# A change to a kernel

A Trainium2 kernel in raw Bass. Each change is traced through the code before it is run; then its result is given, and at the end why.

## The inputs

From the reference program:

~~~python
kernel_name = 'mk_xattn_ffn_d4_seqx_r8_3bca26'
~~~

The reference program's inputs, by name, type and shape:

~~~text
x: float32 [8, 128, 512]
ctx_4096: float32 [8, 128, 512]
mask_1x1xSxS2_ff0: float32 [1, 1, 128, 128]
L0_xattn_Wq: float32 [512, 512]
L0_xattn_Wk: float32 [512, 128]
L0_xattn_Wv: float32 [512, 128]
L0_xattn_Wo: float32 [512, 512]
L0_ffn_c1_w: float32 [16, 512]
L0_ffn_c2_w: float32 [1792, 16]
L0_ffn_w1: float32 [1792, 512]
L0_ffn_w2t: float32 [1792, 512]
L1_xattn_Wq: float32 [1536, 512]
L1_xattn_Wk: float32 [384, 512]
L1_xattn_Wv: float32 [384, 512]
L1_xattn_Wo: float32 [512, 1536]
L1_ffn_W: float32 [512, 512]
L1_ffn_b: float32 [512]
L1_ffn_lora_A: float32 [512, 16]
L1_ffn_lora_B: float32 [16, 512]
L2_xattn_Wq: float32 [4096, 512]
L2_xattn_Wk: float32 [1024, 512]
L2_xattn_Wv: float32 [1024, 512]
L2_xattn_Wo: float32 [512, 4096]
L2_xattn_q_norm_w: float32 [128]
L2_xattn_k_norm_w: float32 [128]
L2_ffn_weight: float32 [512, 512]
L3_ffn_w1: int32 [5504, 64]
L3_ffn_s1: float32 [11008]
L3_ffn_w2: int32 [5504, 64]
L3_ffn_s2: float32 [11008]
L3_ffn_w3: int32 [5504, 64]
L3_ffn_s3: float32 [11008]
~~~

## The kernel

This version passes the check below. Parts that the changes do not touch are left out, as marked.

~~~python
from contextlib import ExitStack
import concourse.bass as bass
from concourse import mybir
F32, F16, BF16, I32 = mybir.dt.float32, mybir.dt.float16, mybir.dt.bfloat16, mybir.dt.int32
ALU, ACT, AX = mybir.AluOpType, mybir.ActivationFunctionType, mybir.AxisListType
P = 128
B = 8
DIM = 512
KT = DIM // P
EPS = 1e-5
WS = 64.0
STAGES, START = 8, 0
class Steps:
    def __init__(self, sem, names):
        self.sem, self.place, self.n = sem, {k: i + 1 for i, k in enumerate(names)}, len(names)
    def count(self, name, turn=0):
        return turn * self.n + self.place[name]
class Banks:
# ... lines 19 to 27 left out
    def filled(self, use):
        return self.filled_sems[self.slot[use]]
    def freed(self, use):
        return self.freed_sems[self.slot[use]]
    def n_free(self, use, turn=0):
        return turn * self.per[self.slot[use]] + self.nth[use] + 1
    def n_filled(self, use, turn=0):
        return turn * self.per[self.slot[use]] + self.nth[use] + 1
    def n_drained(self, use, turn=0):
        return turn * self.per[self.slot[use]] + self.nth[use] + 2
def pair_matmul(pe, out, left, right, start, stop):
    (lh, ll), (rh, rl) = left, right
    pe.matmul(out, lh, rh, start=start, stop=False)
    pe.matmul(out, lh, rl, start=False, stop=False)
    return pe.matmul(out, ll, rh, start=False, stop=stop)
class Kernel:
    def __init__(self, nc, ctx):
        self.nc, self.ctx = nc, ctx
        sb = lambda name, shape, dt: ctx.enter_context(nc.sbuf_tensor(name, shape, dt))
        self.x = sb("x_state", [P, B, DIM], F32)
        self.xn_hi, self.xn_lo = (sb(n, [P, KT, B * P], F16) for n in ("xn_hi", "xn_lo"))
        self.ctx_hi, self.ctx_lo = (sb(n, [P, KT, B * P], F16) for n in ("ctx_hi", "ctx_lo"))
# ... lines 50 to 55 stand in the diff
        self.in_use.append(self.nc.alloc_semaphore(name=name))
        return self.in_use[-1]
    def end_stage(self):
        self.nc.clear_and_free_semaphores(self.in_use)
        self.nc.all_engine_barrier()
        self.in_use = []
def load_and_turn_context(K, x_in, ctx_in):
    nc = K.nc
    with ExitStack() as c:
        cn = c.enter_context(nc.sbuf_tensor("ctx_nat", [P, B, DIM], F32))
        x_in_done, ctx_in_done = K.sem("x_in"), K.sem("ctx_in")
        const_done = K.sem("const")
        uses = list(range(B))
        ring = Banks(K, "cT", K.bank, uses)
        hi_done = Steps(K.sem("ctx_hi_done"), uses)
        with nc.Block() as block:
            @block.sync
            def _(sp):
                sp.dma_start(cn[:, :, :], ctx_in.rearrange("b s d -> s b d")).then_inc(ctx_in_done, 16)
                sp.dma_start(K.x[:, :, :], x_in.rearrange("b s d -> s b d")).then_inc(x_in_done, 16)
                sp.wait_ge(x_in_done, 16)
            @block.gpsimd
            def _(pool):
# ... lines 79 to 85 stand in the diff
            def _(pe):
# ... lines 87 to 93 stand in the diff
                        t = pe.transpose(ring[b][:, k * P:(k + 1) * P], cn[:, b, k * P:(k + 1) * P], K.ident[:, :])
                    t.then_inc(ring.filled(b), 1)
            @block.scalar
            def _(act):
                for b in uses:
                    act.wait_ge(ring.filled(b), ring.n_filled(b))
                    act.activation(K.ctx_hi[:, :, b * P:(b + 1) * P],
                                                  ring[b][:, :].rearrange("p (k t) -> p k t", k=KT), ACT.Copy).then_inc(hi_done.sem, 1)
            @block.vector
            def _(dve):
                for b in uses:
                    dve.wait_ge(hi_done.sem, hi_done.count(b))
                    dve.wait_ge(ring.filled(b), ring.n_filled(b))
                    dve.tensor_tensor(K.ctx_lo[:, :, b * P:(b + 1) * P],
                                                ring[b][:, :].rearrange("p (k t) -> p k t", k=KT),
                                                K.ctx_hi[:, :, b * P:(b + 1) * P], ALU.subtract).then_inc(ring.freed(b), 1)
def layer_norm(K, name, keep=None, turned=True):
    nc = K.nc
    with ExitStack() as c:
        sb = lambda n, shape, dt: c.enter_context(nc.sbuf_tensor(f"{name}_{n}", shape, dt))
        stats, mv, rstd = sb("stats", [P, B, 6], F32), sb("mv", [P, B, 2], F32), sb("rstd", [P, B], F32)
        xn = keep if keep is not None else sb("xn", [P, B, DIM], F32)
        uses = list(range(B))
        ring = Banks(K, f"{name}_b", K.bank, uses)
        stats_done, rstd_done = K.sem(f"{name}_stats"), K.sem(f"{name}_rstd")
        xn_done = Steps(K.sem(f"{name}_xn_done"), uses)
        hi_done = Steps(K.sem(f"{name}_hi"), uses)
        with nc.Block() as block:
            @block.vector
            def _(dve):
# ... lines 124 to 129 left out
                for b in range(B):
                    dve.tensor_scalar(xn[:, b, :], K.x[:, b, :], mv[:, b, 0:1], rstd[:, b:b + 1],
                                                     ALU.subtract, ALU.mult).then_inc(xn_done.sem, 1)
                for b in range(B if turned else 0):
                    dve.wait_ge(hi_done.sem, hi_done.count(b))
                    dve.wait_ge(ring.filled(b), ring.n_filled(b))
                    dve.tensor_tensor(K.xn_lo[:, :, b * P:(b + 1) * P],
                                                ring[b][:, :].rearrange("p (k t) -> p k t", k=KT),
                                                K.xn_hi[:, :, b * P:(b + 1) * P], ALU.subtract).then_inc(ring.freed(b), 1)
            @block.gpsimd
            def _(pool):
# ... lines 141 to 143 left out
                pool.tensor_tensor(rstd[:, :], rstd[:, :], K.half[:, 0:B], ALU.pow).then_inc(rstd_done, 1)
# ... lines 145 to 160 left out
class Attention:
    def __init__(self, name, groups, heads, dim, blocks, rows, per_unit, key_tiles, value_dim, units, banks, plan):
        self.name, self.groups, self.heads, self.dim = name, groups, heads, dim
        self.blocks, self.rows = blocks, rows
        self.per_unit, self.units = per_unit, units
        self.key_tiles, self.value_dim = key_tiles, value_dim
        self.banks, self.plan = banks, plan
        self.packed = name == "a0"
        self.normed = name == "a2"
WQ, WO = [("wq", i) for i in range(KT)], [("wo", i) for i in range(KT)]
A0 = Attention("a0", 4, 8, 16, 1, 128, 4, 1, 32, 2, dict(made=1, s=2, ot=1, pt=2, o=1, y=1), {
    4: ["wq", "wk", "wv"], 5: [("k", 0)], 6: [("q", 0, 0)], 7: [("v", 0)],
    0: [("k", 1)], 1: [("q", 0, 1)], 2: [("v", 1)], 3: ["wo"]})
A1 = Attention("a1", 4, 4, 96, 4, 96, 2, 2, 96, 2, dict(made=2, s=2, pt=2, o=1, y=1), {
    4: ["wk", "wv"] + WQ, 5: [("k", 0), ("k", 2), ("q", 0, 0)], 6: [("q", 1, 0), ("q", 2, 0), ("v", 0)],
# ... lines 176 to 182 stand in the diff
    3: WO})
def attention(K, A, wq, wk, wv, wo, mask=None, qw=None, kw=None):
    nc, N, G, R, D = K.nc, A.name, A.groups, A.rows, A.dim
    T = B * P
    scale = float(D) ** -0.5
    nt = A.key_tiles * B
    lag_turn, lag_mix, lag_out, lag_add = 1, 2, 3, 4
    heads_of = lambda j: range(j * A.per_unit, (j + 1) * A.per_unit)
    is_turn = lambda g, n: isinstance(g, int) and g == n
    with ExitStack() as c:
        sb = lambda n, shape, dt: c.enter_context(nc.sbuf_tensor(f"{N}_{n}", shape, dt))
        pair = lambda n, shape: (sb(n + "_hi", shape, F16), sb(n + "_lo", shape, F16))
        sem = lambda n: K.sem(f"{N}_{n}")
        if A.packed:
            nq, nk, nv = (sb(n, [P, KT, w], F32) for n, w in (("nq", P), ("nk", A.value_dim), ("nv", A.value_dim)))
            no = sb("no", [P, 1, DIM], F32)
            spread = sb("spread", [P, A.heads, P], F16)
            kb = [pair(f"kb{i}", [P, A.heads, P]) for i in range(2)]
            o_nat = sb("o_nat", [P, P], F32)
        else:
            nq = sb("nq", [R, A.blocks, DIM], F32)
            nk, nv = sb("nk", [R, DIM], F32), sb("nv", [R, DIM], F32)
            no = sb("no", [P, KT, A.blocks * R], F32)
        wq_p, wk_p = pair("wq", [P, KT, A.blocks * R]), pair("wk", [P, KT, R])
        wv_p, wo_p = pair("wv", [P, KT, A.value_dim]), pair("wo", [R, A.blocks, DIM])
        q_p, k_p, v_p = pair("q", [R, A.blocks, T]), pair("k", [R, nt * P]), pair("v", [P, nt, A.value_dim])
# ... lines 209 to 216 stand in the diff
            mk = sb("mask", [P, P], F32)
            masked = [sb(f"masked{i}", [P, A.heads, P], F32) for i in range(2)]
            square = [sb(f"square{i}", [P, 512], F32) for i in range(A.blocks)]
            k_ss, k_r = sb("k_ss", [P, B], F32), sb("k_r", [P, B], F32)
            q_r = sb("q_r", [P, 2, A.heads * 4], F32)
            kn = sb("kn", [P, B, P], F32)
            wcol, wqk = sb("wcol", [P, 2], F32), sb("wqk", [P, 1], F32)
        per_v = 4
        made = [use for i in (4, 5, 6, 7, 0, 1, 2, 3) for use in A.plan[i]]
        prep = [use for use in made if use[0] == "w" or use[0] in ("wq", "wo")]
        banked = [use for use in made if not (A.packed and use in prep)]
        last_of = lambda kinds, half: [use for i in range(4) for use in A.plan[4 - 4 * half + i] if use[0] in kinds][-1]
        free_banks = iter(K.bank)
        take = lambda name, uses: Banks(K, f"{N}_{name}", [next(free_banks) for _ in range(A.banks[name])], uses)
        units = [(b, j) for b in range(B) for j in range(A.units)]
        ring, s_bank, pt_bank = take("made", banked), take("s", units), take("pt", units)
        o_bank, y_bank = take("o", list(range(B))), take("y", list(range(B)))
        every_bank = [ring, s_bank, pt_bank, o_bank, y_bank]
        if A.packed:
            ot_bank = take("ot", list(range(B)))
            every_bank.append(ot_bank)
        qkv_in, wo_in = sem("qkv_in"), sem("wo_in")
# ... lines 239 to 245 stand in the diff
        if A.packed:
            lo_done = Steps(sem("lo_done"), prep)
            kb_done, spread_done = Steps(sem("kb_done"), list(range(B))), sem("spread_done")
        if A.normed:
            col_in, wqk_done = sem("col_in"), sem("wqk_done")
            halves = [0, 1]
            ss_done, ks_done = Steps(sem("ss_done"), halves), Steps(sem("ks_done"), halves)
            rk_done, rq_done = Steps(sem("rk_done"), halves), Steps(sem("rq_done"), halves)
            sq_done = Steps(sem("sq_done"), [use for use in made if use[0] == "q"])
        def planned(g, i):
            if i >= B or i >= 4 and is_turn(g, G - 1):
                return []
            return [(g if i < 4 else g + 1, use) for use in A.plan[i]]
        def lagged(g, i, lag):
            b = i - lag
            if b >= B or b < 0 and is_turn(g, 0):
                return []
            return [(g, b)] if b >= 0 else [(g - 1, b + B)]
# ... lines 264 to 278 left out
        def views(use):
# ... lines 280 to 296 left out
            if A.key_tiles == 1:
                return ([t[:, i * 512:(i + 1) * 512] for t in k_p], ring[use][0:R, :],
                        wqk[:, 0:1] if A.normed else scale / WS)
# ... lines 300 to 310 left out
        with nc.Block() as block:
            @block.sync
            def _(sp):
# ... lines 314 to 333 left out
                if A.normed:
# ... lines 335 to 349 left out
            def _(pe):
# ... lines 351 to 357 left out
                def weights_ready(g, use):
                    if A.packed:
                        pe.wait_ge(lo_done.sem, lo_done.count(use, g))
                    else:
                        pe.wait_ge(ring.freed(use), ring.n_drained(use, g))
# ... lines 363 to 391 left out
                def turned_keys(g, use):
                    pe.wait_ge(ring.freed(("kn", use[1])), ring.n_drained(("kn", use[1]), g))
# ... lines 394 to 419 left out
                makers = {"w": turned_weight, "wq": turned_weight, "wo": turned_weight, "kn": keys_by_row,
                          "k": turned_keys if A.normed else keys, "v": values, "q": queries, "ssq": sum_squares}
# ... lines 422 to 425 left out
                def scores(g, b):
                    if b % 4 == 0:
                        done = last_of(("q", "k"), b // 4)
                        pe.wait_ge(ring.freed(done), ring.n_drained(done, g))
                    if A.packed:
                        pe.wait_ge(kb_done.sem, kb_done.count(b, g))
                    for j in range(A.units):
                        pe.wait_ge(s_bank.freed((b, j)), s_bank.n_free((b, j), g))
                        out = s_bank[(b, j)]
# ... lines 435 to 444 left out
                        m.then_inc(s_bank.filled((b, j)), 1)
                def turn_probs(g, b):
                    for j in range(A.units):
                        pe.wait_ge(normal_done.sem, normal_done.count((b, j), g))
                        pe.wait_ge(pt_bank.freed((b, j)), pt_bank.n_free((b, j), g))
                        for n in range(4):
                            t, h = divmod(n, A.per_unit)
                            src = h * A.key_tiles + t
                            m = pe.transpose(pt_bank[(b, j)][:, n * P:(n + 1) * P],
                                             normal[b % 2][:, j, src * P:(src + 1) * P], K.ident[:, :])
                        m.then_inc(pt_bank.filled((b, j)), 1)
                def mix_values(g, b):
                    per = per_v // A.key_tiles
                    if b % per == 0:
                        pe.wait_ge(ring.freed(("v", b // per)), ring.n_drained(("v", b // per), g))
                    pe.wait_ge(o_bank.freed(b), o_bank.n_free(b, g))
                    for j in range(A.units):
                        pe.wait_ge(pt_bank.freed((b, j)), pt_bank.n_drained((b, j), g))
                        if A.packed:
                            for n in range(4):
                                h = 4 * j + n
                                left = tuple(p[:, j, n * P:(n + 1) * P] for p in pt_p[b % 2])
                                right = tuple(p[:, b, 16 * j:16 * j + 16] for p in v_p)
                                m = pair_matmul(pe, o_bank[b][:, 16 * h:16 * h + 16], left, right, True, True)
                        else:
                            w = A.per_unit * P
                            for t in range(A.key_tiles):
                                left = tuple(p[:, b * A.key_tiles + t, :] for p in v_p)
                                right = tuple(p[:, j, t * w:(t + 1) * w] for p in pt_p[b % 2])
# ... lines 474 to 476 left out
                def turn_heads(g, b):
                    pe.wait_ge(o_bank.freed(b), o_bank.n_drained(b, g))
                    pe.wait_ge(ot_bank.freed(b), ot_bank.n_free(b, g))
                    pe.transpose(ot_bank[b][:, 0:P], o_nat[:, :], K.ident[:, :]).then_inc(ot_bank.filled(b), 1)
                def project_out(g, b):
# ... lines 482 to 484 left out
                    pe.wait_ge(banks.freed(b), banks.n_drained(b, g))
# ... lines 486 to 490 left out
                def step(g, i):
                    if i < B:
                        scores(g, i)
                    for t, b in lagged(g, i, lag_out) if A.packed else []:
                        turn_heads(t, b)
                    for t, b in lagged(g, i, lag_turn):
# ... lines 497 to 499 left out
                    for t, b in lagged(g, i, lag_out):
                        project_out(t, b)
                    for t, b in lagged(g, i, lag_mix):
# ... lines 503 to 508 left out
            def _(act):
# ... lines 510 to 522 left out
                def high(g, use):
# ... lines 524 to 532 left out
                    elif use[0] != "ssq":
# ... lines 534 to 537 left out
                        if A.normed and use[0] == "q":
                            act.activation(square[use[1]][:, :], ring[use][:, :], ACT.Square, scale=1.0 / WS).then_inc(sq_done.sem, 1)
                def exponentials(g, i):
                    act.wait_ge(max_done.sem, max_done.count(i, g))
                    for t, b in lagged(g, i, 2):
                        act.wait_ge(normal_done.sem, normal_done.count((b, A.units - 1), t))
                    for j in range(A.units):
                        w = A.key_tiles * P
                        for n, h in enumerate(heads_of(j)):
                            src = masked[i % 2][:, h, :] if A.normed else s_bank[(i, j)][:, n * w:(n + 1) * w]
                            m = act.activation(probs[i % 2][:, j, n * w:(n + 1) * w], src, ACT.Exp,
                                               bias=negmax[i % 2][:, h:h + 1],
                                               accum_out=total[i % 2][:, h:h + 1])
                        if not A.normed:
                            m.then_inc(s_bank.freed((i, j)), 1)
# ... lines 553 to 560 stand in the diff
                    for t, b in lagged(g, i, lag_turn):
# ... lines 562 to 567 stand in the diff
                        act.wait_ge(o_bank.filled(b), o_bank.n_filled(b, t))
                        if A.packed:
                            act.activation(o_nat[:, :], o_bank[b][:, 0:P], ACT.Copy).then_inc(o_bank.freed(b), 1)
                        else:
                            act.activation(o_p[0][:, :, :], o_view(b), ACT.Copy).then_inc(o_hi.sem, 1)
                if A.normed:
                    act.wait_ge(wqk_done, 1)
                for i in range(4, B):
                    for use in A.plan[i]:
                        high(0, use)
                all_turns(act, step)
            @block.vector
            def _(dve):
# ... lines 581 to 589 left out
                def low(g, use):
                    if use not in banked:
                        dve.wait_ge(hi_done.sem, hi_done.count(use, g))
                        for dst, nat in packed_weight(use):
                            m = dve.scalar_tensor_tensor(dst[1], nat, WS, dst[0], ALU.mult, ALU.subtract)
# ... lines 595 to 607 left out
                    else:
                        dst, src, factor = views(use)
                        dve.wait_ge(hi_done.sem, hi_done.count(use, g))
                        if A.normed and use[0] == "q":
                            dve.wait_ge(sq_done.sem, sq_done.count(use, g))
                        dve.wait_ge(ring.filled(use), ring.n_filled(use, g))
                        dve.scalar_tensor_tensor(dst[1], src, factor, dst[0], ALU.mult, ALU.subtract).then_inc(ring.freed(use), 1)
                def spread_keys(g, b):
                    if b % 4 == 0:
                        dve.wait_ge(ring.freed(("k", b // 4)), ring.n_drained(("k", b // 4), g))
                    for t, prev in lagged(g, b, 2):
                        dve.wait_ge(s_bank.filled((prev, 1)), s_bank.n_filled((prev, 1), t))
                    for half in range(2):
                        m = dve.tensor_tensor(kb[b % 2][half][:, :, :],
                                              k_p[half][:, b * P:(b + 1) * P].unsqueeze(1).to_broadcast([P, A.heads, P]),
# ... lines 623 to 628 stand in the diff
                            if i % 4 == 0:
                                dve.wait_ge(rq_done.sem, rq_done.count(i // 4, g))
                            for h in range(A.heads):
                                r = 4 * h + i % 4
                                m = dve.scalar_tensor_tensor(masked[i % 2][:, h, :], s_bank[(i, 0)][:, h * P:(h + 1) * P],
                                                             q_r[:, i // 4, r:r + 1], mk[:, :], ALU.mult, ALU.add)
                            m.then_inc(s_bank.freed((i, 0)), 1)
                            dve.wait_ge(s_bank.freed((i, 0)), s_bank.n_drained((i, 0), g))
                            m = dve.tensor_reduce(negmax[i % 2][:, :], masked[i % 2][:, :, :], AX.X, ALU.max, negate=True)
                        else:
                            m = dve.tensor_reduce(negmax[i % 2][:, j * A.per_unit:(j + 1) * A.per_unit],
                                                  s_bank[(i, j)][:, :].rearrange("p (h n) -> p h n", h=A.per_unit),
                                                  AX.X, ALU.max, negate=True)
                    m.then_inc(max_done.sem, 1)
# ... lines 643 to 671 stand in the diff
                        spread_keys(g + 1, 0)
                    for t, b in lagged(g, i, lag_mix) if not A.packed else []:
                        dve.wait_ge(o_hi.sem, o_hi.count(b, t))
                        dve.wait_ge(o_bank.filled(b), o_bank.n_filled(b, t))
                        dve.tensor_tensor(o_p[1][:, :, :], o_view(b), o_p[0][:, :, :], ALU.subtract).then_inc(o_bank.freed(b), 1)
                if A.normed:
                    dve.wait_ge(col_in, 48)
                    dve.tensor_scalar(wqk[:, :], wcol[:, 0:1], wcol[:, 1:2], scale, ALU.mult, ALU.mult).then_inc(wqk_done, 1)
                    dve.wait_ge(wqk_done, 1)
                for i in range(4, B):
                    for use in A.plan[i]:
                        low(0, use)
                if A.packed:
                    dve.wait_ge(spread_done, 3)
                    spread_keys(0, 0)
                all_turns(dve, step)
            @block.gpsimd
            def _(pool):
                def root(g, use):
                    half = use[1]
                    if use[0] == "kn":
                        r = k_r[:, 4 * half:4 * half + 4]
                        pool.wait_ge(ks_done.sem, ks_done.count(half, g))
                        pool.tensor_tensor(r, r, K.half[:, 0:4], ALU.pow).then_inc(rk_done.sem, 1)
                    if use[0] == "ssq":
                        r = q_r[:, half, :]
                        pool.wait_ge(ring.freed(use), ring.n_drained(use, g))
# ... lines 699 to 709 stand in the diff
                    for t, use in planned(g, i):
                        root(t, use)
                if A.packed:
                    pool.memset(spread[:, :, :], 1.0).then_inc(spread_done, 1)
                    pool.wait_ge(spread_done, 1)
                    pool.affine_select(out=spread[:, :, :], in_=spread[:, :, :], compare_op=ALU.is_ge, fill=0.0,
                                       base=0, pattern=[[-16, A.heads], [0, P]], channel_multiplier=1).then_inc(spread_done, 1)
                    pool.wait_ge(spread_done, 2)
                    pool.affine_select(out=spread[:, :, :], in_=spread[:, :, :], compare_op=ALU.is_ge, fill=0.0,
                                       base=15, pattern=[[16, A.heads], [0, P]], channel_multiplier=-1).then_inc(spread_done, 1)
                for i in range(4, B):
                    for use in A.plan[i]:
                        root(0, use)
                all_turns(pool, step)
class Layers:
    def __init__(self, name, hidden):
# ... lines 726 to 731 left out
def ffn(K, L, up_p, down_p, gate_p=None, first_of=None):
    nc, N = K.nc, L.name
    HT = B * P // 2
    with ExitStack() as c:
        sb = lambda n, shape, dt: c.enter_context(nc.sbuf_tensor(f"{N}_{n}", shape, dt))
# ... lines 737 to 739 left out
        y_bank = Banks(K, f"{N}_y", K.bank[0:4], list(range(4)))
        up_bank = [Banks(K, f"{N}_up{j}", K.bank[4 + j:5 + j], ["t"]) for j in range(2)]
        side_bank = [Banks(K, f"{N}_side{j}", K.bank[6 + j:7 + j], ["t"]) for j in range(2)]
        per = lambda n: [Steps(K.sem(f"{N}_{n}{j}"), ["t"]) for j in range(2)]
# ... lines 744 to 754 left out
        with nc.Block() as block:
# ... lines 756 to 795 left out
            def _(act):
                def tile_pair(half, tiles, first, last):
                    for f, j, turn in tiles:
# ... lines 799 to 803 left out
                        act.wait_ge((side_bank if gate_p else up_bank)[j].freed("t"), (side_bank if gate_p else up_bank)[j].n_drained("t", turn))
# ... lines 805 to 808 left out
            def _(dve):
                def tile_pair(half, tiles, first, last):
                    for f, j, turn in tiles:
                        n = L.rows(f)
                        dve.wait_ge(side_bank[j].filled("t"), side_bank[j].n_filled("t", turn))
                        if gate_p:
                            dve.wait_ge(up_bank[j].freed("t"), up_bank[j].n_drained("t", turn))
                            dve.scalar_tensor_tensor(h[j][0:n, :], side_bank[j]["t"][0:n, :], 1.0 / WS,
                                                                       act_f[j][0:n, :], ALU.mult, ALU.mult).then_inc(side_bank[j].freed("t"), 1)
                        else:
# ... lines 819 to 822 left out
                            dve.wait_ge(side_bank[j].freed("t"), side_bank[j].n_drained("t", turn))
# ... lines 824 to 828 left out
                        dve.scalar_tensor_tensor(h_lo[j][0:n, :], h[j][0:n, :], scale_by, h_hi[j][0:n, :],
                                                                   ALU.mult, ALU.subtract).then_inc(lo_done[j].sem, 1)
# ... lines 831 to 836 left out
def top_of_blocks_ffn(K, c1, c2, w1, w2):
# ... lines 838 to 841 left out
    PARTS, PB = HID // PART, PART // BLK
    with ExitStack() as c:
        sb = lambda n, shape, dt, cc=c: cc.enter_context(nc.sbuf_tensor(f"f0_{n}", shape, dt))
# ... lines 845 to 847 left out
        before, ident16 = sb("before", [P, P], BF16), sb("ident16", [P, P], BF16)
        with ExitStack() as cc:
# ... lines 850 to 856 left out
            hi_done = Steps(K.sem("f0_whi"), [u for u in uses] + ["w2a", "w2b"])
            const_done = K.sem("f0_const")
# ... lines 859 to 870 left out
            with nc.Block() as block:
# ... lines 872 to 878 left out
                def _(pool):
                    pool.memset(before[:, :], 1.0).then_inc(const_done, 1)
                    pool.memset(ident16[:, :], 0.0).then_inc(const_done, 1)
                    pool.wait_ge(const_done, 2)
                    pool.affine_select(out=ident16[:, :], in_=ident16[:, :], compare_op=ALU.not_equal, fill=1.0,
                                       base=0, pattern=[[-1, P]], channel_multiplier=1).then_inc(const_done, 1)
                    pool.affine_select(out=before[:, :], in_=before[:, :], compare_op=ALU.is_ge, fill=0.0,
                                       base=-1, pattern=[[1, P]], channel_multiplier=-1).then_inc(const_done, 1)
                    pool.wait_ge(const_done, 4)
                    blocks = before[:, :].rearrange("p (j q) -> p j q", q=BLK)
                    pool.affine_select(out=blocks, in_=blocks, compare_op=ALU.is_ge, fill=0.0,
                                       base=0, pattern=[[-BLK, P // BLK], [0, BLK]], channel_multiplier=1).then_inc(const_done, 1)
                    pool.memset(c2_s[:, :], 0.0).then_inc(const_done, 1)
                    pool.memset(cx_s[:, :], 0.0).then_inc(const_done, 1)
                @block.tensor
                def _(pe):
# ... lines 895 to 906 left out
                    pe.wait_ge(ring.freed("c1"), ring.n_drained("c1"))
# ... lines 908 to 920 left out
                def _(act):
                    act.wait_ge(const_done, 7)
# ... lines 923 to 932 left out
                def _(dve):
                    for use in uses:
                        dst, src, by = views(use)
                        dve.wait_ge(hi_done.sem, hi_done.count(use))
                        dve.scalar_tensor_tensor(dst[1], src, by, dst[0], ALU.mult, ALU.subtract).then_inc(ring.freed(use), 1)
                    dve.wait_ge(hi_done.sem, hi_done.count("w2a"))
                    dve.scalar_tensor_tensor(w2_p[1][:, 0:NT // 2, :], n2[:, 0:NT // 2, :], WS, w2_p[0][:, 0:NT // 2, :],
                                             ALU.mult, ALU.subtract)
                    dve.wait_ge(hi_done.sem, hi_done.count("w2b"))
                    dve.scalar_tensor_tensor(w2_p[1][:, NT // 2:, :], n2[:, NT // 2:, :], WS, w2_p[0][:, NT // 2:, :],
                                             ALU.mult, ALU.subtract)
# ... lines 944 to 946 left out
        s_bank = Banks(K, "f0_s", K.bank[0:4], list(range(PARTS)))
        t_bank = Banks(K, "f0_t", K.bank[4:6], [0, 1])
        top_done = Steps(K.sem("f0_top"), list(range(PARTS)))
        HT = NT // 2
        with nc.Block() as block:
            @block.tensor
            def _(pe):
                for banks in (s_bank, t_bank):
                    for freed in banks.freed_sems:
                        pe.sem_inc(freed, 1)
                with pe.Fori(0, B) as b:
                    for i in range(PARTS):
                        pe.wait_ge(s_bank.freed(i), s_bank.n_free(i, b))
                        m = pe.matmul(s_bank[i][:, 0:PART], cx_s[:, bass.ds(b * P, P)], c2_s[:, i * PART:(i + 1) * PART],
                                      start=True, stop=True)
                        m.then_inc(s_bank.filled(i), 1)
                    pe.wait_ge(s_bank.freed(PARTS - 1), s_bank.n_drained(PARTS - 1, b))
# ... lines 964 to 979 left out
            def _(dve):
                with dve.Fori(0, B) as b:
                    for i in range(PARTS):
                        dve.wait_ge(s_bank.filled(i), s_bank.n_filled(i, b))
                        blocks = s_bank[i][:, 0:PART].rearrange("p (n k) -> p n k", k=BLK)
                        dve.tensor_reduce(top[:, i, :], blocks, AX.X, ALU.max).then_inc(top_done.sem, 1)
                        dve.wait_ge(top_done.sem, top_done.count(i, b))
                        dve.tensor_tensor(mask[:, i * PART:(i + 1) * PART].rearrange("p (n k) -> p n k", k=BLK),
                                                      blocks, top[:, i, :].unsqueeze(2).to_broadcast([P, PB, BLK]),
                                                      ALU.is_equal).then_inc(s_bank.freed(i), 1)
        ffn(K, L, w1_p, w2_p, first_of=(mask_t, before))
def rotated_ffn(K, w, bias, lora_a, lora_b, hadamard):
# ... lines 992 to 994 left out
    with ExitStack() as c:
        sb = lambda n, shape, dt: c.enter_context(nc.sbuf_tensor(f"f1_{n}", shape, dt))
# ... lines 997 to 1006 left out
        hi_done = Steps(K.sem("f1_hi"), ["b", "bias"] + ts)
        lo_done = Steps(K.sem("f1_lo"), ["b", "bias"])
# ... lines 1009 to 1015 left out
        with nc.Block() as block:
# ... lines 1017 to 1027 left out
            def _(pe):
# ... lines 1029 to 1041 left out
                pe.wait_ge(ring.freed("a"), ring.n_drained("a"))
# ... lines 1043 to 1053 left out
                pe.wait_ge(ring.freed(("m", KT - 1)), ring.n_drained(("m", KT - 1)))
# ... lines 1055 to 1076 left out
            def _(dve):
                dve.wait_ge(hi_done.sem, hi_done.count("b"))
                dve.scalar_tensor_tensor(b_p[1][:, :], nb[:, :], lora_by, b_p[0][:, :], ALU.mult, ALU.subtract).then_inc(lo_done.sem, 1)
                dve.wait_ge(hi_done.sem, hi_done.count("bias"))
                dve.scalar_tensor_tensor(bias_p[1][:, :], nbias[:, :], WS, bias_p[0][:, :], ALU.mult, ALU.subtract).then_inc(lo_done.sem, 1)
                for use in ts:
                    dst, src, by = views(use)
                    dve.wait_ge(hi_done.sem, hi_done.count(use))
                    dve.scalar_tensor_tensor(dst[1], src, by, dst[0], ALU.mult, ALU.subtract).then_inc(ring.freed(use), 1)
# ... lines 1086 to 1090 left out
def quantised_ffn(K, weight):
# ... lines 1092 to 1094 left out
    with ExitStack() as c:
        sb = lambda n, shape, dt: c.enter_context(nc.sbuf_tensor(f"f2_{n}", shape, dt))
# ... lines 1097 to 1103 left out
        inw, amax_done, whole_done, const_done = (K.sem(f"f2_{n}") for n in ("inw", "amax", "whole", "const"))
# ... lines 1105 to 1107 left out
        q_done = Steps(K.sem("f2_q"), [0, 1])
        scales = 4
        with nc.Block() as block:
# ... lines 1111 to 1114 left out
            def _(pool):
                pool.memset(ident16[:, :], 0.0).then_inc(const_done, 1)
                pool.wait_ge(const_done, 1)
                pool.affine_select(out=ident16[:, :], in_=ident16[:, :], compare_op=ALU.not_equal, fill=1.0,
                                   base=0, pattern=[[-1, P]], channel_multiplier=1).then_inc(const_done, 1)
                pool.wait_ge(const_done, 2)
# ... lines 1121 to 1123 left out
            def _(dve):
# ... lines 1125 to 1129 left out
                def round_fp8(dst, src, by, j, wait):
# ... lines 1131 to 1135 left out
                    return dve.tensor_tensor(dst, tw[j][:, :], bits, ALU.subtract)
# ... lines 1137 to 1143 left out
                link(dve.reciprocal(inv[:, :], whole[:, :]))
                link(dve.tensor_scalar(scale[:, :], inv[:, :], FP8_MAX, None, ALU.mult))
                link(dve.reciprocal(back[:, :], scale[:, :]))
# ... lines 1147 to 1165 left out
            def _(pe):
# ... lines 1167 to 1169 left out
                pe.wait_ge(const_done, 2)
                with pe.Fori(0, B // 2) as i:
# ... lines 1172 to 1178 left out
                    for j in range(2):
                        pe.wait_ge(t_bank.freed(j), t_bank.n_drained(j, i))
# ... lines 1181 to 1193 left out
def lag_attention(K, ctx_in, t):
# ... lines 1195 to 1199 left out
    with ExitStack() as c:
        sb = lambda n, shape, dt=F32, cc=c: cc.enter_context(nc.sbuf_tensor(f"x3_{n}", shape, dt))
# ... lines 1202 to 1205 left out
        with ExitStack() as cc:
            rows, vspec = sb("rows", [P, B, DIM], F32, cc), sb("vspec", [P, 2, P], F32, cc)
            uses = [(b, kind, part) for b in range(B) for kind in "kv" for part in range(2)]
            ring = Banks(K, "x3_s", K.bank, uses)
            with nc.Block() as block:
# ... lines 1211 to 1216 left out
                def _(pe):
# ... lines 1218 to 1222 left out
                    for use in uses:
                        b, kind, part = use
                        pe.wait_ge(ring.freed(use), ring.n_free(use))
                        lhs, n = (spec, FREQ) if kind == "k" else (vspec, P)
                        pe.matmul(ring[use][0:n, :], lhs[:, part, :], rows[:, b, :], start=True, stop=True).then_inc(ring.filled(use), 1)
                @block.scalar
                def _(act):
                    for use in uses:
                        b, kind, part = use
                        dst, n = (k_hat, FREQ) if kind == "k" else (v_hat, P)
                        act.wait_ge(ring.filled(use), ring.n_filled(use))
                        act.activation(dst[0:n, b, part, :], ring[use][0:n, :], ACT.Copy).then_inc(ring.freed(use), 1)
# ... lines 1235 to 1238 left out
        negmax, total, recip, spacer = sb("negmax", [P, KT]), sb("total", [P, KT]), sb("recip", [P, KT]), sb("spacer", [P, 1])
# ... lines 1240 to 1244 left out
        step1 = lambda n: Steps(K.sem(f"x3_{n}"), ["x"])
        qprod_done, qspec_done, oprod_done, ospec_done = (step1(n) for n in ("qprod", "qspec", "oprod", "ospec"))
        negmax_done, exp_done, recip_done, weight_done, wt_done = (step1(n) for n in ("negmax", "exp", "recip", "weight", "wt"))
        own = Steps(K.sem("x3_own"), ["top8", "left8", "next8", "needle", "left9", "picked", "total"])
# ... lines 1249 to 1257 left out
        with nc.Block() as block:
            @block.tensor
            def _(pe):
# ... lines 1261 to 1263 left out
                def step(f, m, l, j):
# ... lines 1265 to 1270 left out
                    if f is not None:
                        for bank, part in ((qr_bank, 0), (qi_bank, 1)):
                            pe.wait_ge(bank.freed("x"), bank.n_free("x", f))
                            pe.matmul(bank["x"][0:FREQ, :], spec[:, part, :], K.xn_rows[:, bass.ds(f, 1), :],
                                                start=True, stop=True).then_inc(bank.filled("x"), 1)
                    if l is not None:
                        pe.wait_ge(t_bank.freed("x"), t_bank.n_drained("x", l))
                        for bank, part in ((pr_bank, 0), (pi_bank, 1)):
                            pe.wait_ge(bank.freed("x"), bank.n_free("x", l))
                            pe.matmul(bank["x"][:, :], pspec[:, part, :], w_t[:, :], start=True, stop=True).then_inc(bank.filled("x"), 1)
                    if f is not None:
                        pe.wait_ge(qspec_done.sem, qspec_done.count("x", f))
                        pe.wait_ge(c_bank.freed("x"), c_bank.n_free("x", f))
                        for k in range(KT):
                            for part in range(2):
                                i = pe.matmul(c_bank["x"][:, k * P:(k + 1) * P], q_spec[:, part, k * P:(k + 1) * P],
                                              inv[:, part, :], start=(part == 0), stop=(part == 1))
                        i.then_inc(c_bank.filled("x"), 1)
                    if l is not None:
                        pe.wait_ge(ospec_done.sem, ospec_done.count("x", l))
                        pe.wait_ge(y_bank.freed("x"), y_bank.n_free("x", l))
                        for part in range(2):
                            i = pe.matmul(y_bank["x"][:, :], oinv[:, part, :], o_spec[:, part, :],
                                          start=(part == 0), stop=(part == 1))
# ... lines 1295 to 1297 left out
            def _(act):
                def step(f, m, l, j):
# ... lines 1300 to 1302 left out
                    if f is not None:
                        act.wait_ge(c_bank.filled("x"), c_bank.n_filled("x", f))
                        if l is not None:
                            act.wait_ge(own.sem, own.count("total", l))
                        act.activation(corr[j][:, :, :], c_bank["x"][:, :].rearrange("p (k n) -> p k n", k=KT),
                                                   ACT.Copy).then_inc(c_bank.freed("x"), 1)
                    if m is not None:
# ... lines 1310 to 1312 left out
                        i.then_inc(exp_done.sem, 1)
                over_steps(act, step)
            @block.vector
            def _(dve):
                def step(f, m, l, j):
                    if f is not None:
# ... lines 1319 to 1321 left out
                        kr, ki = (k_hat[:, bass.ds(f, 1), part, :] for part in range(2))
# ... lines 1323 to 1327 left out
                    if l is not None:
# ... lines 1329 to 1331 left out
                        vr, vi = (v_hat[:, bass.ds(l, 1), part, :] for part in range(2))
# ... lines 1333 to 1337 left out
                    if m is not None:
                        values = corr[1 - j]
                        dve.wait_ge(c_bank.freed("x"), c_bank.n_drained("x", m))
# ... lines 1341 to 1362 left out
                        dve.wait_ge(exp_done.sem, exp_done.count("x", m))
# ... lines 1364 to 1367 left out
                        dve.tensor_reduce(total[:, :], picked[:, :, :], AX.X, ALU.add).then_inc(own.sem, 1)
                        dve.wait_ge(own.sem, own.count("total", m))
                        dve.reciprocal(recip[:, :], total[:, :]).then_inc(recip_done.sem, 1)
# ... lines 1371 to 1376 left out
            def _(pool):
                def step(f, m, l, j):
                    if f is not None:
                        pool.wait_ge(qi_bank.freed("x"), qi_bank.n_drained("x", f))
                        pool.wait_ge(qr_bank.freed("x"), qr_bank.n_drained("x", f))
                        pool.wait_ge(c_bank.filled("x"), c_bank.n_filled("x", f - 1)) if not isinstance(f, int) or f else None
                        pool.tensor_tensor(q_spec[:, 0, :], q_prod[:, 0, :], q_prod[:, 1, :], ALU.add)
                        pool.tensor_tensor(q_spec[:, 1, :], q_prod[:, 2, :], q_prod[:, 3, :], ALU.subtract).then_inc(qspec_done.sem, 1)
                    if l is not None:
                        pool.wait_ge(pr_bank.freed("x"), pr_bank.n_drained("x", l))
                        pool.wait_ge(pi_bank.freed("x"), pi_bank.n_drained("x", l))
                        pool.wait_ge(y_bank.filled("x"), y_bank.n_filled("x", l - 1)) if not isinstance(l, int) or l else None
                        pool.tensor_tensor(o_spec[:, 0, :], o_prod[:, 0, :], o_prod[:, 1, :], ALU.add)
                        pool.tensor_tensor(o_spec[:, 1, :], o_prod[:, 2, :], o_prod[:, 3, :], ALU.subtract).then_inc(ospec_done.sem, 1)
                    if m is not None:
                        pool.wait_ge(recip_done.sem, recip_done.count("x", m))
                        pool.wait_ge(t_bank.filled("x"), t_bank.n_filled("x", m - 1)) if not isinstance(m, int) or m else None
                        pool.tensor_tensor(weight[:, :, :], picked[:, :, :],
                                                              recip[:, :].unsqueeze(2).to_broadcast([P, KT, P]), ALU.mult).then_inc(weight_done.sem, 1)
                over_steps(pool, step)
def packed_ffn(K, w1, s1, w2, s2, w3, s3):
# ... lines 1398 to 1404 left out
    with ExitStack() as c:
        sb = lambda n, shape, dt, cc=c: cc.enter_context(nc.sbuf_tensor(f"f3_{n}", shape, dt))
        pair = lambda n, shape: (sb(n + "_hi", shape, F16), sb(n + "_lo", shape, F16))
        w1_p, w3_p, w2_p = pair("w1", [P, KT, HID]), pair("w3", [P, KT, HID]), pair("w2", [P, NT, DIM])
        with ExitStack() as cc:
# ... lines 1410 to 1419 left out
            hi_done = Steps(K.sem("f3_whi"), uses)
            split_done = Steps(K.sem("f3_split"), [(m, n) for m in mats for n in ("high", "and")])
            flat_done = Steps(K.sem("f3_flat"), mats)
# ... lines 1423 to 1431 left out
            with nc.Block() as block:
# ... lines 1433 to 1455 left out
                def _(dve):
                    def unpack(m, n):
# ... lines 1458 to 1462 left out
                        by = lambda half: scales[:, 0:n, half:half + 1].to_broadcast([P, n, GROUP])
# ... lines 1464 to 1467 left out
                    for m in mats:
# ... lines 1469 to 1471 left out
                        for t in range(NT):
# ... lines 1473 to 1475 left out
                            dve.scalar_tensor_tensor(dst[1], src, WS, dst[0], ALU.mult, ALU.subtract).then_inc(ring.freed(use), 1)
# ... lines 1477 to 1503 left out
        ffn(K, L, w1_p, w2_p, gate_p=w3_p)
def build(nc, a, out):
    with ExitStack() as ctx:
        K = Kernel(nc, ctx)
# ... lines 1508 to 1530 left out
def stage_4(K, a):
    layer_norm(K, "n4")
    attention(K, A2, *(a[f"L2_xattn_{w}"] for w in ("Wq", "Wk", "Wv", "Wo")), mask=a["mask_1x1xSxS2_ff0"],
# ... lines 1534 to 1578 left out
~~~

## The check

Each version is built for the chip and then run in the instruction-level simulator with its race detector on. The run must end, and the outputs must be finite and agree with the reference within bounds. A version can fail by a data race, a semaphore race, a deadlock, NaN or inf, wrong values, a read of memory that it has not written, or a refusal by the build. The simulator fills memory that was never written with NaN and refuses most reads of bytes that still belong to an earlier tile.

## Change 1, to the kernel above

~~~diff
--- before.py
+++ after.py
@@ -50,6 +50,7 @@
         self.ident = sb("ident", [P, P], F32)
         self.ones = sb("ones", [P, P], F32)
         self.half = sb("half", [P, 32], F32)
+        self.minus_one = sb("minus_one", [P, 4], F32)
         self.bank = [ctx.enter_context(nc.psum_tensor(f"bank{i}", [P, 512], F32)) for i in range(8)]
         self.in_use = []
     def sem(self, name):
@@ -79,7 +80,8 @@
                 pool.memset(K.ident[:, :], 0.0).then_inc(const_done, 1)
                 pool.memset(K.ones[:, :], 1.0).then_inc(const_done, 1)
                 pool.memset(K.half[:, :], -0.5).then_inc(const_done, 1)
-                pool.wait_ge(const_done, 3)
+                pool.memset(K.minus_one[:, :], -1.0).then_inc(const_done, 1)
+                pool.wait_ge(const_done, 4)
                 pool.affine_select(out=K.ident[:, :], in_=K.ident[:, :], compare_op=ALU.not_equal, fill=1.0,
                                    base=0, pattern=[[-1, P]], channel_multiplier=1).then_inc(const_done, 1)
             @block.tensor
@@ -87,7 +89,7 @@
                 for banks in (ring,):
                     for freed in banks.freed_sems:
                         pe.sem_inc(freed, 1)
-                pe.wait_ge(const_done, 4)
+                pe.wait_ge(const_done, 5)
                 pe.wait_ge(ctx_in_done, 16)
                 for b in uses:
                     for k in range(KT):
@@ -176,7 +178,7 @@
     7: [("v", 1), ("q", 3, 0)],
     0: [("k", 1), ("k", 3)], 1: [("q", 0, 1), ("q", 1, 1)], 2: [("q", 2, 1), ("q", 3, 1), ("v", 2)],
     3: WO + [("v", 3)]})
-A2 = Attention("a2", 8, 4, 128, 4, 128, 4, 1, 128, 1, dict(made=3, s=2, pt=1, o=1, y=1), {
+A2 = Attention("a2", 8, 4, 128, 4, 128, 4, 1, 128, 1, dict(made=4, s=1, pt=1, o=1, y=1), {
     4: ["wk", "wv"] + WQ, 5: [("kn", 0), ("kn", 1)], 6: [("q", 0, 0), ("q", 1, 0), ("k", 0)],
     7: [("q", 2, 0), ("q", 3, 0), ("v", 0), ("ssq", 0)],
     0: [("q", 0, 1), ("k", 1)], 1: [("q", 1, 1), ("q", 2, 1)], 2: [("q", 3, 1), ("v", 1), ("ssq", 1)],
@@ -209,8 +211,8 @@
         probs = [sb(f"probs{i}", [P, A.units, 512], F32) for i in range(2)]
         normal = [sb(f"normal{i}", [P, A.units, 512], F32) for i in range(2)]
         negmax = [sb(f"negmax{i}", [P, A.heads], F32) for i in range(2)]
+        recip = [sb(f"recip{i}", [P, A.heads], F32) for i in range(2)]
         total = [sb(f"total{i}", [P, A.heads], F32) for i in range(2)]
-        recip = [sb(f"recip{i}", [P, A.heads], F32) for i in range(2)]
         pt_p = [pair(f"pt{i}", [P, A.units, 512]) for i in range(2)]
         o_p = pair("o", [R, A.blocks, P])
         if A.normed:
@@ -239,7 +241,7 @@
         hi_done = Steps(sem("hi_done"), [u for u in made if u[0] not in ("kn", "ssq")])
         exp_done = Steps(sem("exp_done"), list(range(B)))
         max_done = Steps(sem("max_done"), list(range(B)))
-        recip_done = Steps(sem("recip_done"), list(range(B)))
+        recip_done = Steps(sem("recip_done"), units)
         normal_done = Steps(sem("normal_done"), units)
         pt_hi = Steps(sem("pt_hi"), units)
         o_hi = Steps(sem("o_hi"), list(range(B)))
@@ -553,8 +555,6 @@
                     if A.normed:
                         m.then_inc(exp_done.sem, 1)
                 def step(g, i):
-                    if i < B:
-                        exponentials(g, i)
                     for t, b in lagged(g, i, lag_out) if A.packed else []:
                         act.wait_ge(ot_bank.filled(b), ot_bank.n_filled(b, t))
                         act.activation(o_p[0][:, 0, :], ot_bank[b][:, 0:P], ACT.Copy).then_inc(o_hi.sem, 1)
@@ -562,6 +562,8 @@
                         for j in range(A.units):
                             act.wait_ge(pt_bank.filled((b, j)), pt_bank.n_filled((b, j), t))
                             act.activation(pt_p[b % 2][0][:, j, :], pt_bank[(b, j)][:, :], ACT.Copy).then_inc(pt_hi.sem, 1)
+                    if i < B:
+                        exponentials(g, i)
                     for t, use in planned(g, i):
                         high(t, use)
                     for t, b in lagged(g, i, lag_mix):
@@ -623,6 +625,11 @@
                                               spread[:, :, :], ALU.mult)
                     m.then_inc(kb_done.sem, 1)
                 def maxima(g, i):
+                    for t, b in lagged(g, i, 2):
+                        if A.normed:
+                            dve.wait_ge(exp_done.sem, exp_done.count(b, t))
+                        else:
+                            dve.wait_ge(s_bank.freed((b, A.units - 1)), s_bank.n_drained((b, A.units - 1), t))
                     for j in range(A.units):
                         dve.wait_ge(s_bank.filled((i, j)), s_bank.n_filled((i, j), g))
                         if A.normed:
@@ -643,29 +650,23 @@
                 def step(g, i):
                     if i < B:
                         maxima(g, i)
+                    for t, b in lagged(g, i, lag_turn):
+                        for j in range(A.units):
+                            dve.wait_ge(pt_hi.sem, pt_hi.count((b, j), t))
+                            dve.wait_ge(pt_bank.filled((b, j)), pt_bank.n_filled((b, j), t))
+                            dve.tensor_tensor(pt_p[b % 2][1][:, j, :], pt_bank[(b, j)][:, :], pt_p[b % 2][0][:, j, :],
+                                              ALU.subtract).then_inc(pt_bank.freed((b, j)), 1)
                     for t, b in lagged(g, i, lag_add):
                         dve.wait_ge(y_bank.filled(b), y_bank.n_filled(b, t))
                         dve.scalar_tensor_tensor(K.x[:, b, :], y_bank[b][:, :], 1.0 / WS, K.x[:, b, :],
                                                  ALU.mult, ALU.add).then_inc(y_bank.freed(b), 1)
                     if A.packed and i + 1 < B:
                         spread_keys(g, i + 1)
-                    if i < B:
-                        if A.normed:
-                            dve.wait_ge(exp_done.sem, exp_done.count(i, g))
-                        else:
-                            dve.wait_ge(s_bank.freed((i, A.units - 1)), s_bank.n_drained((i, A.units - 1), g))
-                        dve.reciprocal(recip[i % 2][:, :], total[i % 2][:, :]).then_inc(recip_done.sem, 1)
                     for t, b in lagged(g, i, lag_out) if A.packed else []:
                         dve.wait_ge(o_hi.sem, o_hi.count(b, t))
                         dve.wait_ge(ot_bank.filled(b), ot_bank.n_filled(b, t))
                         dve.tensor_tensor(o_p[1][:, 0, :], ot_bank[b][:, 0:P], o_p[0][:, 0, :],
                                           ALU.subtract).then_inc(ot_bank.freed(b), 1)
-                    for t, b in lagged(g, i, lag_turn):
-                        for j in range(A.units):
-                            dve.wait_ge(pt_hi.sem, pt_hi.count((b, j), t))
-                            dve.wait_ge(pt_bank.filled((b, j)), pt_bank.n_filled((b, j), t))
-                            dve.tensor_tensor(pt_p[b % 2][1][:, j, :], pt_bank[(b, j)][:, :], pt_p[b % 2][0][:, j, :],
-                                              ALU.subtract).then_inc(pt_bank.freed((b, j)), 1)
                     for t, use in planned(g, i):
                         low(t, use)
                     if A.packed and i + 1 == B and not is_turn(g, G - 1):
@@ -699,11 +700,17 @@
                         pool.tensor_tensor(r, r, K.half[:, 0:4 * A.blocks], ALU.pow).then_inc(rq_done.sem, 1)
                 def step(g, i):
                     if i < B:
-                        pool.wait_ge(recip_done.sem, recip_done.count(i, g))
                         for t, b in lagged(g, i, 2):
                             pool.wait_ge(pt_bank.filled((b, A.units - 1)), pt_bank.n_filled((b, A.units - 1), t))
                         for j in range(A.units):
                             h0, n = j * A.per_unit, A.per_unit
+                            if A.normed:
+                                pool.wait_ge(exp_done.sem, exp_done.count(i, g))
+                            else:
+                                pool.wait_ge(s_bank.freed((i, j)), s_bank.n_drained((i, j), g))
+                            sums = total[i % 2][:, h0:h0 + n]
+                            pool.tensor_tensor(recip[i % 2][:, h0:h0 + n], sums, K.minus_one[:, 0:n], ALU.pow).then_inc(recip_done.sem, 1)
+                            pool.wait_ge(recip_done.sem, recip_done.count((i, j), g))
                             r = recip[i % 2][:, h0:h0 + n].unsqueeze(2).to_broadcast([P, n, 512 // n])
                             part = lambda t: t[i % 2][:, j, :].rearrange("p (h n) -> p h n", h=n)
                             pool.tensor_tensor(part(normal), part(probs), r, ALU.mult).then_inc(normal_done.sem, 1)
~~~

### Trace

1. Hunks in order.
- `minus_one`: new SBUF tensor [P, 4] F32, 16 bytes per partition.
- Context stage: one more `memset` on `const_done`; Pool waits for 4, PE for 5.
- `A2`: banks become made=4, s=1, pt=1, o=1, y=1.
- `recip`/`total`: declaration order.
- `recip_done`: names become `units`, 16 per turn in A0 and A1, 8 in A2.
- ACT `step`: `exponentials` goes below the `pt_hi` copies.
- DVE `maxima`: new waits at lag 2.
- DVE `step`: the pt low halves move up, the `reciprocal` and its wait go.
- Pool `step`: computes `recip` by `ALU.pow`, with waits per unit.

2. Constants. Pool increments `const_done` four times by memsets, waits for 4, then `affine_select` makes 5. PE's `pe.wait_ge(const_done, 5)` is met only after the select. `K.minus_one` is written here by its own name over all four columns, and its first read is in a later stage, behind the context stage. Reads use `K.minus_one[:, 0:n]` with n = per_unit: 4, 2, 4. In bounds.

3. Operand legality. `pool.tensor_tensor(recip..., sums, K.minus_one[:, 0:n], ALU.pow)`: all three are fp32 SBUF, which Pool reaches; PSUM is not touched. The same opcode form already runs as `pool.tensor_tensor(rstd[:, :], rstd[:, :], K.half[:, 0:B], ALU.pow)`. The values: `total` is a sum of exponentials with the row maximum subtracted, so at least about 1, and its power −1 is the reciprocal. Two Pool inputs start at partition 0. No NaN source appears.

4. Banks of A2. 4+1+1+1+1 = 8, and `take` draws them from eight; A2 is not packed, so no `ot_bank`. Does one score bank stall PE? Units = 1, so uses (0,0)..(7,0) share slot 0, per = 8. `n_free((b,0), g)` = 8g+b+1, and the initial `sem_inc` gives 1. `scores(0, 0)` passes at 1; DVE's last masked instruction for i=0 raises it to 2; `scores(0, 1)` needs 2. DVE's own wait `n_drained((0,0))` = 2 is met by its own increment. Turn 1, b=0 needs 9 = 1 + 8. The release comes from `maxima(i)` in DVE step i, which needs only `scores(i)` and the lag-2 exponentials, so there is no cycle. Four made banks loosen the reuse distance from three to four uses; over the wrap the last uses of plan 3 are drained by DVE in step 3, before plan 4 asks.

5. Data handed to Pool, non-normed. Unit j waits `s_bank.freed((i, j))` at `n_drained`. That increment sits on the last activation of unit j, whose earlier heads ran on the same queue; the ScalarE queue is strict FIFO by the Trainium skill's page "TensorE: Matmul & The Clock Gate". FIFO issue alone is not completion, yet these accumulator outputs and `probs` were handed over by this increment for the last unit before, and the head writes occupy disjoint bytes on one in-order datapath. Question: could the two units' increments be mixed up? In A0 and A1 s=2 and units=2, so the units alternate slots and each has its own semaphore. For (0,1): initial 1, then 2 after its exponentials; `n_drained` = 0+0+2 = 2. At (1,1), 3. No other increment can meet it.

6. Normed hand-over. `m.then_inc(exp_done.sem, 1)` follows the single unit's heads; Pool waits `exp_done.count(i, g)` = 8g+i+1. It covers all four heads of `total`.

7. Same-engine read after write on Pool. `recip` is written with `recip_done`, then `pool.wait_ge(recip_done.sem, recip_done.count((i, j), g))` precedes the multiply. For A0, i=0: counts 1, 2; i=7: 15, 16; turn 1 begins at 17. One increment per (i, j), Pool alone: exact. This satisfies the GPSIMD page's warning that consecutive Pool instructions are no barrier.

8. Reuse of `recip[i % 2]` and `total[i % 2]`. The earlier order came through DVE. Now ACT's `exponentials(i)` waits `normal_done((i-2, last))` before writing `total`, and that multiply follows the read of `total` through the `recip_done` wait. Pool's write of `recip` at i waits on an exponential of i, hence on the last multiply of i-2. For earlier unit j=0 of i-2, its multiply precedes unit 1's on the same queue and has the same partitions per core. Closed by the chain.

9. Waits removed from DVE. The old wait for exponentials(i) also guarded `negmax` and `masked` two steps later. Now `maxima(i)` begins with exp_done(i-2), or with `s_bank.freed((i-2, last))`. First trips: g=0, i=0,1 give an empty list, and no earlier reader exists. Middle: i=5 waits exp 3. Turn 1, i=0 yields (g-1, 6): A2 count 8·0+7 = 7, the exponentials that last read parity 0. The guard is exact. Both units of `negmax` are covered, since the last unit's exponentials come after the first's on ACT.
`spread_keys` keeps its own `s_bank.filled((prev, 1))` wait. The `kn`, `ssq` lows are partly left out; `q_r` is overwritten by DVE itself after its maxima reads, and `rq_done` still gates half 1 at i=4.

10. Reordering on ACT and DVE: is there a cycle? ACT step i first waits `pt_bank.filled(i-1)`. PE `turn_probs(i-1)` comes after `scores(i)` in step i. `scores(i)` needs banks freed by ACT or DVE in step i-1, and for A0 `kb_done(i)` from DVE step i-1. `turn_probs(i-1)` needs `normal_done(i-1)`, from Pool step i-1 after ACT's exponentials(i-1), and `pt_bank` freed by DVE for i-2 in step i-1. All lie earlier. Then DVE's pt low waits `pt_hi(i-1)`, ACT's first work of step i. `exponentials(i)` waits `max_done(i)`, which DVE issues before pt low. Pool step i then proceeds. A0's `turn_heads(i-3)` comes ahead of `turn_probs`; it needs `o_bank` drained by ACT in step i-1 and `ot_bank` by DVE in step i-1. No loop. The PE planned-work lines are partly left out.

11. Buffers written sooner. `pt_p[b % 2]` at b=i-1 was read by `mix_values(i-3)` in PE step i-1; both writers wait `pt_bank.filled(i-1)`, whose matmul follows on PE, and the TensorE page states that matmuls complete in program order. `q_p`, `k_p` writes still wait on `ring.filled`. `probs` and `normal` keep their lag-2 waits.

12. Weighing. No fault is met on the printed lines. The riskiest new access is DVE's overwrite of `masked`/`negmax` without the old exponential wait, closed by `dve.wait_ge(exp_done.sem, exp_done.count(b, t))` and its `s_bank.freed` sibling; next is Pool's `recip`, closed by the `recip_done` wait. The remaining doubt lies in the left-out loop driver and PE lines. The forecast is a pass.

Verdict before the run: it passes the check (chance of passing: 88 in 100).

### Result

The version passed the check.

## Why change 1 passed

A near version was refused by the build:

~~~text
AssertionError: tensor_tensor on nc.gpsimd: divide with in0 dt.float32, in1 dt.float32 and out dt.float32 has no Pool-engine datapath: with a floating-point out the Pool engine runs only pow, or add, subtract and mult on floating-point inputs (neuron-cc: NCC_IBIR766 "the Pool engine only supports pow/add/subtract/mult for float TensorTensor", or NCC_IXCG966 / NCC_IXCG083 when in0 is a 32- or 64-bit integer); use nc.vector.tensor_tensor
  line 685, in attention: @block.gpsimd
  line 723, in _: all_turns(pool, step)
  line 264, in all_turns: step(0, i)
  line 709, in step: pool.tensor_tensor(part(normal), part(probs), r, ALU.divide).then_inc(normal_done.sem, 1)
~~~

From that version to this one (the hunks that bear on the fault; one other is left out):

~~~diff
--- before.py
+++ after.py
@@ -51,4 +51,5 @@
         self.ones = sb("ones", [P, P], F32)
         self.half = sb("half", [P, 32], F32)
+        self.minus_one = sb("minus_one", [P, 4], F32)
         self.bank = [ctx.enter_context(nc.psum_tensor(f"bank{i}", [P, 512], F32)) for i in range(8)]
         self.in_use = []
@@ -80,5 +81,6 @@
                 pool.memset(K.ones[:, :], 1.0).then_inc(const_done, 1)
                 pool.memset(K.half[:, :], -0.5).then_inc(const_done, 1)
-                pool.wait_ge(const_done, 3)
+                pool.memset(K.minus_one[:, :], -1.0).then_inc(const_done, 1)
+                pool.wait_ge(const_done, 4)
                 pool.affine_select(out=K.ident[:, :], in_=K.ident[:, :], compare_op=ALU.not_equal, fill=1.0,
                                    base=0, pattern=[[-1, P]], channel_multiplier=1).then_inc(const_done, 1)
@@ -210,4 +212,5 @@
         normal = [sb(f"normal{i}", [P, A.units, 512], F32) for i in range(2)]
         negmax = [sb(f"negmax{i}", [P, A.heads], F32) for i in range(2)]
+        recip = [sb(f"recip{i}", [P, A.heads], F32) for i in range(2)]
         total = [sb(f"total{i}", [P, A.heads], F32) for i in range(2)]
         pt_p = [pair(f"pt{i}", [P, A.units, 512]) for i in range(2)]
@@ -239,4 +242,5 @@
         exp_done = Steps(sem("exp_done"), list(range(B)))
         max_done = Steps(sem("max_done"), list(range(B)))
+        recip_done = Steps(sem("recip_done"), units)
         normal_done = Steps(sem("normal_done"), units)
         pt_hi = Steps(sem("pt_hi"), units)
@@ -705,7 +709,10 @@
                             else:
                                 pool.wait_ge(s_bank.freed((i, j)), s_bank.n_drained((i, j), g))
-                            r = total[i % 2][:, h0:h0 + n].unsqueeze(2).to_broadcast([P, n, 512 // n])
+                            sums = total[i % 2][:, h0:h0 + n]
+                            pool.tensor_tensor(recip[i % 2][:, h0:h0 + n], sums, K.minus_one[:, 0:n], ALU.pow).then_inc(recip_done.sem, 1)
+                            pool.wait_ge(recip_done.sem, recip_done.count((i, j), g))
+                            r = recip[i % 2][:, h0:h0 + n].unsqueeze(2).to_broadcast([P, n, 512 // n])
                             part = lambda t: t[i % 2][:, j, :].rearrange("p (h n) -> p h n", h=n)
-                            pool.tensor_tensor(part(normal), part(probs), r, ALU.divide).then_inc(normal_done.sem, 1)
+                            pool.tensor_tensor(part(normal), part(probs), r, ALU.mult).then_inc(normal_done.sem, 1)
                     for t, use in planned(g, i):
                         root(t, use)
~~~

The easiest place to break was Pool's division by the exponential sums, moved there from DVE's removed `dve.reciprocal`. The near version wrote `pool.tensor_tensor(part(normal), part(probs), r, ALU.divide)`. The build refused it: with a floating-point output, `tensor_tensor` on Pool runs only pow, or add, subtract and mult on floating-point inputs. That rule comes from the message, not from a skill page.

This version splits the operation into two legal ones: `pool.tensor_tensor(recip[i % 2][:, h0:h0 + n], sums, K.minus_one[:, 0:n], ALU.pow)`, then `ALU.mult`. The exponent is written by `pool.memset(K.minus_one[:, :], -1.0)`, and its four columns cover n of 4, 2 and 4.

The split adds a read after write, ordered by `pool.wait_ge(recip_done.sem, recip_done.count((i, j), g))`. With names `units` there is one increment for each count: 1 and 2 at i=0 in A0, 15 and 16 at i=7. The near version has no such intermediate, and its build stopped at the refused opcode, so no version without this wait is shown.

The DVE waits removed around `masked` and `negmax` are replaced by the lag-2 waits at the head of `maxima`, such as `dve.wait_ge(exp_done.sem, exp_done.count(b, t))`.

The trace in hindsight. The forecast was right. Step 3 decided the near version's point: pow already ran on Pool as `rstd`'s root. Steps 7, 8 and 9 closed the ordering; their counts recompute correctly.

Step 10 is false where it says "ACT step i first waits `pt_bank.filled(i-1)`" and "ACT's first work of step i": in packed A0 the `lag_out` loop comes first, with `ot_bank.filled(b)` for b = i-3 and a copy into `o_p`. The no-cycle finding survives, since `turn_heads(i-3)` needs only work from step i-1.

Step 4 is false where it says that `maxima(i)` "needs only `scores(i)` and the lag-2 exponentials": in A2, at i=0 and i=4, it also waits `rq_done`, which Pool's `root` raises for the `ssq` uses. Plans 7 and 2 place those uses in earlier steps, so this wait adds no cycle.

Steps 4 and 10 rest partly on left-out `Banks`, driver and PE lines, and step 9's `q_r` remark on the left-out `ssq` write. The pass settles these doubts for the simulator only; the chip is not run.

To carry over. When an elementwise division moves to Pool, check that the ALU operation is one the build allows there for floats; if it is split into pow and mult, check who writes the exponent and that a semaphore wait or an explicit drain orders the intermediate.
